# A change to a kernel

A Trainium2 kernel in raw Bass. Each change is traced through the code before it is run; then its result is given, and at the end why.

## The inputs

From the reference program:

~~~python
kernel_name = 'mk_dlrm_tower_d1_rec_r8_d8b130'
~~~

The reference program's inputs, by name, type and shape:

~~~text
dense_ctx: float32 [1024, 16]
ids: int32 [1024, 24]
tbl_0: float32 [125000, 16]
tbl_1: float32 [1250, 16]
tbl_2: float32 [1000, 16]
tbl_3: float32 [1000, 16]
tbl_4: float32 [1000, 16]
tbl_5: float32 [125000, 16]
tbl_6: float32 [12500, 16]
tbl_7: float32 [1250, 16]
tbl_8: float32 [1250, 16]
tbl_9: float32 [1000, 16]
tbl_10: float32 [125000, 16]
tbl_11: float32 [12500, 16]
tbl_12: float32 [125000, 16]
tbl_13: float32 [1000, 16]
tbl_14: float32 [12500, 16]
tbl_15: float32 [1000, 16]
tbl_16: float32 [1250, 16]
tbl_17: float32 [1000, 16]
tbl_18: float32 [125000, 16]
tbl_19: float32 [1250, 16]
tbl_20: float32 [1000, 16]
tbl_21: float32 [1000, 16]
tbl_22: float32 [1250, 16]
tbl_23: float32 [1250, 16]
W_top1: float32 [208, 512]
b_top1: float32 [512]
W_top2: float32 [512, 256]
b_top2: float32 [256]
W_top3: float32 [256, 1]
L0_rec_W0: float32 [576, 64]
L0_rec_W1: float32 [1536, 64]
L0_rec_W2: float32 [1536, 64]
~~~

## The kernel

This version passes the check below. Parts that the changes do not touch are left out, as marked.

~~~python
from contextlib import ExitStack
import concourse.bass as bass
from concourse import mybir
F32 = mybir.dt.float32
ALU = mybir.AluOpType
ACT = mybir.ActivationFunctionType
AX = mybir.AxisListType
BATCH, F, D, H, DENSE = 1024, 24, 16, 64, 16
M1, M2 = 512, 256
TILE_ROWS = 128
TILES = BATCH // TILE_ROWS
# ... lines 12 to 21 stand in the diff
NP2 = NI * NJ
J3 = F // 2 + 1
# ... lines 24 to 47 stand in the diff
    HOT = [(k, c) for k in range(SETS) for c in range(chunks[k])]
    ctx = ExitStack()
    with ctx:
        def sb(name, shape, dt=F32):
            return ctx.enter_context(nc.sbuf_tensor(name, shape, dt))
        def bank(name):
            return ctx.enter_context(nc.psum_tensor(name, [128, 512], F32))
# ... lines 55 to 67 stand in the diff
        wt2_sb = sb("wt2_sb", [128, M1 // 128, M2])
        wt3_sb = sb("wt3_sb", [128, M2 // 128])
        bt1_sb = sb("bt1_sb", [128, M1 // 128])
        bt2_sb = sb("bt2_sb", [128, M2 // 128])
# ... lines 72 to 99 stand in the diff
        ps_g = [bank(f"ps_g{q}") for q in range(2)]
        ps_x0 = bank("ps_x0")
        ps_x0r = ps_x0
        ps_tower = bank("ps_tower")
        ps_small = [ps_g, ps_x2]
        ids_in = sem("ids_in")
        small_rows_in = sem("small_rows_in")
        small_in = [sem(f"small_in{k}") for k in range(SETS)]
        small_ids_in = [sem(f"small_ids_in{k}") for k in range(SETS)]
# ... lines 109 to 148 stand in the diff
        block = ctx.enter_context(nc.Block())
        @block.gpsimd
# ... lines 151 to 174 stand in the diff
            sp.dma_start(small_rows_sb[:, :], small_rows).then_inc(small_rows_in, 16)
            for k in range(SETS):
                src = small_ids[k:k + 1, :].to_broadcast([CR, FR * TILE_ROWS])
                sp.dma_start(small_ids_sb[k][:, :], src).then_inc(small_ids_in[k], 16)
                at = slice(sum(chunks[:k]), sum(chunks[:k + 1]))
                sp.dma_start(small_sb[:, at, :, :], small_tables[:, at, :, :]).then_inc(small_in[k], 16)
# ... lines 181 to 276 stand in the diff
        @block.vector
        def _(dve):
            dve.wait_ge(small_rows_in, 16)
# ... lines 280 to 296 stand in the diff
                .then_inc(w0_ready, 1)
            def by_d(x):
# ... lines 299 to 352 stand in the diff
        def _(pe):
# ... lines 354 to 360 stand in the diff
                for i in range(NI):
                    last = turn_x0_part(t, i)
                last.then_inc(x0_turned, 1)
# ... lines 364 to 383 stand in the diff
                pe.wait_ge(x2_copied, u + 1)
                after(pe, x2r_copied, u)
                for k in range(KB):
                    last = nc.tensor.transpose(ps_x2r[:, 128 * k:128 * (k + 1)],
                                               x2_sb[:, 128 * k:128 * (k + 1)], id_sb[:, :])
                last.then_inc(x2_turned, 1)
            def turn_x0_blocks(u, tiles_turned):
                pe.wait_ge(blocks_ready, u + 1)
                pe.wait_ge(x0_copied, tiles_turned)
                after(pe, diag_ready, u)
# ... lines 394 to 410 stand in the diff
                    pe.wait_ge(g_copied, 2 * W * (g + 1))
                    after(pe, y_ready, g)
                for j in js:
                    for q in range(2):
                        last = mm(ps_tower[H * (1 - q):H * (2 - q), 0:GQ], w2_sb[:, j, :],
                                  G[:, j, GQ * q:GQ * (q + 1)], j == 0, j == F // 2 - 1)
                if js[-1] == F // 2 - 1:
                    last.then_inc(z3_summed, 1)
            def sum_h1(g, m, banks=(ps_tower,)):
                if m == 0:
                    pe.wait_ge(z12_ready, 4 * (g + 1))
# ... lines 422 to 424 left out
                ps = banks[m % len(banks)][:, 0:GROWS]
                mm(ps, wt1a_sb[:, 128 * m:128 * (m + 1)], z1_dense[:, :], True, False)
                mm(ps, wt1b_sb[:, 128 * m:128 * (m + 1)], z23[:, :], False, True).then_inc(h1_summed, 1)
            def sum_h2(g, m, banks=(ps_tower,)):
# ... lines 429 to 431 left out
                for k in range(M1 // 128):
                    last = mm(banks[m % len(banks)][:, 0:GROWS], wt2_sb[:, k, 128 * m:128 * (m + 1)],
                              h1[k][:, :], k == 0, k == M1 // 128 - 1)
                last.then_inc(h2_summed, 1)
            def sum_y(g):
                pe.wait_ge(h2_ready, M2 // 128 * (g + 1))
                for k in range(M2 // 128):
                    last = mm(ps_tower[0:1, 0:GROWS], wt3_sb[:, k:k + 1], h2[k][:, :], k == 0, k == M2 // 128 - 1)
                last.then_inc(y_summed, 1)
            def tower(g, w, n):
                if w == 0 and n in (8, 9, 10):
                    at = 4 * (n - 8)
                    sum_z3(g, range(at, at + F // 6))
# ... lines 445 to 447 left out
                    sum_h1(g, 3)
                if (w, n) == (2, 8):
                    sum_h2(g, 0)
                if (w, n) == (3, 2):
# ... lines 452 to 480 stand in the diff
                if c == 0:
                    pe.wait_ge(small_in[k], 16)
                pe.wait_ge(hot_ready, n + 1)
                for f in range(FR):
                    g, half = f % 4, f // 4
# ... lines 486 to 512 stand in the diff
            for m in range(M2 // 128):
                sum_h2(GROUPS - 1, m, (ps_tower, ps_x0))
            sum_y(GROUPS - 1)
        @block.scalar
        def _(act):
# ... lines 518 to 576 stand in the diff
                    after(act, z12_ready, 4 * g)
                at = GQ * q + ROWS_Q * w
                nc.scalar.copy(
                    G[:, :, at:at + ROWS_Q].rearrange("p j (k b) -> p k j b", b=RB),
                    ps_g[q][:, 0:KB * J3 * RB].rearrange("p (k j b) -> p k j b", k=KB, j=J3))\
                    .then_inc(g_copied, 1)
            def copy_z12(g):
                act.wait_ge(z1_ready, W * (g + 1))
                act.wait_ge(g_copied, 2 * W * (g + 1))
# ... lines 586 to 593 stand in the diff
                act.wait_ge(z3_summed, g + 1)
                for q in range(2):
                    nc.scalar.copy(z23[H:2 * H, GQ * q:GQ * (q + 1)], ps_tower[H * (1 - q):H * (2 - q), 0:GQ])\
                        .then_inc(z3_ready, 1)
            def relu_h1(g, m, banks=(ps_tower,)):
                act.wait_ge(h1_summed, M1 // 128 * g + m + 1)
                if m == 0:
                    after(act, h2_summed, M2 // 128 * g)
                nc.scalar.activation(h1[m][:, :], banks[m % len(banks)][:, 0:GROWS], ACT.Relu, bias=bt1_sb[:, m:m + 1])\
                    .then_inc(h1_ready, 1)
            def relu_h2(g, m, banks=(ps_tower,)):
                act.wait_ge(h2_summed, M2 // 128 * g + m + 1)
                if m == 0:
                    after(act, y_summed, g)
                nc.scalar.activation(h2[m][:, :], banks[m % len(banks)][:, 0:GROWS], ACT.Relu, bias=bt2_sb[:, m:m + 1])\
# ... lines 609 to 644 stand in the diff
                    relu_h1(g - 1, 2)
                if towers and w == 2:
                    relu_h2(g - 1, 0)
                if towers and w == 3:
                    copy_y(g - 1)
            def copy_small(k):
                act.wait_ge(hot_used, sum(chunks[:k + 1]))
                for g in range(4):
# ... lines 653 to 659 stand in the diff
            act.wait_ge(x0_copied, 1)
# ... lines 661 to 684 stand in the diff
                relu_h1(GROUPS - 1, m, (ps_tower, ps_x0))
            for m in range(M2 // 128):
                relu_h2(GROUPS - 1, m, (ps_tower, ps_x0))
            copy_y(GROUPS - 1)
def kernel(**inputs):
# ... lines 690 to 693 left out
    a = {k: np.asarray(v) for k, v in inputs.items()}
    rows = [a[f"tbl_{f}"].shape[0] for f in range(F)]
    by_size = sorted(range(F), key=lambda f: rows[f])
# ... lines 697 to 703 stand in the diff
        at = cr * sum(chunks[:k])
        for n, f in enumerate(fs):
            small_tables[n, at:at + rows[f]] = a[f"tbl_{f}"]
    ids = a["ids"][:, order]
    w0 = a["L0_rec_W0"].reshape(F, F, H)[order][:, order]
    w0a = np.zeros((HR, FR, NI, H), w0.dtype)
    w0b = np.zeros((HR, FR, NI, H), w0.dtype)
    for i in range(NI):
        for g in range(HR):
# ... lines 713 to 719 stand in the diff
        "dense_t": a["dense_ctx"].reshape(GROUPS, W, 2, ROWS_Q, DENSE).transpose(4, 0, 2, 1, 3).reshape(DENSE, BATCH),
        "ids": ids.reshape(TILES, 128, F).transpose(1, 0, 2).reshape(128, TILES * F),
        "small_ids": ids[0:TILE_ROWS, FR:].transpose(1, 0).reshape(SETS, FR * TILE_ROWS),
        "small_tables": small_tables.reshape(FR, sum(chunks), cr, D).transpose(2, 1, 0, 3),
# ... lines 724 to 730 stand in the diff
        "bt1": a["b_top1"].reshape(M1 // 128, 128).transpose(1, 0),
        "wt2": a["W_top2"].reshape(M1 // 128, 128, M2).transpose(1, 0, 2),
        "bt2": a["b_top2"].reshape(M2 // 128, 128).transpose(1, 0),
        "wt3": a["W_top3"].reshape(M2 // 128, 128).transpose(1, 0),
        "ident": np.eye(128, dtype=np.float32),
        "mask": np.tile(np.eye(RB, dtype=np.float32), (128 // RB, 1)),
    }
    for f in range(F):
# ... lines 739 to 741 left out
    ap = {k: nc.dram_tensor(k, v.shape, mb.dt.from_np(v.dtype), kind="ExternalInput").ap()
          for k, v in arrays.items()}
    out = nc.dram_tensor("y", (1, BATCH), F32, kind="ExternalOutput").ap()
    cin_tower(nc, ap["dense_t"], ap["ids"], [ap[f"tbl_{f}"] for f in order],
              ap["small_ids"], ap["small_tables"], ap["small_rows"], chunks, ap["w0a"], ap["w0b"],
              ap["w1"], ap["w2"], (ap["wt1_z1_dense"], ap["wt1_z2_z3"]), ap["bt1"], ap["wt2"], ap["bt2"],
              ap["wt3"], ap["ident"], ap["mask"], out)
    y = run_bass_kernel_spmd(nc, [arrays], core_ids=[0]).results[0]["y"]
    return y.reshape(GROUPS, 2, W, ROWS_Q).transpose(0, 2, 1, 3).reshape(BATCH, 1)
~~~

## The check

Each version is built for the chip and then run in the instruction-level simulator with its race detector on. The run must end, and the outputs must be finite and agree with the reference within bounds. A version can fail by a data race, a semaphore race, a deadlock, NaN or inf, wrong values, a read of memory that it has not written, or a refusal by the build. The simulator fills memory that was never written with NaN and refuses most reads of bytes that still belong to an earlier tile. The race detector takes semaphore waits and drains, with what follows from them, as order. Queue order serves between TensorE's matmuls and transposes, except in the row-tile case below; on another engine it does not order a compute instruction's write after an earlier compute instruction's read, whatever the distance. It also counts as data races, when nothing orders them, two engines on one PSUM bank and 32-partition quadrant, reads included; two matmuls from different row tiles of one tiling mode into one bank and quadrant; and two Pool instructions in which different Q7 cores both read or both write the same 16 partitions, the cores being counted from each operand's start partition. A wait on an engine's compute instruction covers its earlier compute instructions. Most reads of SBUF or PSUM bytes last written under another tensor's name are refused, padding included.

## Change 1, to the kernel above

~~~diff
--- before.py
+++ after.py
@@ -12,10 +12,10 @@
 UNITS = 2 * TILES
 W = 4
 GROUPS = UNITS // W
-COLS = TILE_ROWS * D // 2
+ROWS_U = TILE_ROWS // 2
+COLS = ROWS_U * D
 HALF = COLS // 2
 RB = 8
-ROWS_U = TILE_ROWS // 2
 KB = HALF // 128
 FR, HR = 8, 16
 NI, NJ = F // FR, H // HR
@@ -24,24 +24,23 @@
 ROWS_Q = KB * RB
 GQ = W * ROWS_Q
 GROWS = 2 * GQ
-NHALF = 2
-LOADED = [slice(0, 64), slice(64, 128), slice(0, 128)]
 QUARTERS = 4
+SHIFT = ROWS_U // QUARTERS
+PAD = SHIFT * (QUARTERS - 1)
 SETS = 2
 ZR = 5
-BEFORE = 2
-SLOT = [("x2", n) for n in range(BEFORE)] + [("x1", i) for i in range(NI)] + \
-       [("x2", n) for n in range(BEFORE, NP2)]
+AS = 3
 WARM = (20, 40, 10, 8, 40)
-LAST_SLOT = [s for s in SLOT if s[0] == "x2"]
 X0_STORES = 16 * 3
-PER_SLOT = len(SLOT)
-POS = {s: n for n, s in enumerate(SLOT)}
-assert PER_SLOT % ZR == 0
+PER_SLOT = NI + NP2
 def diag_block(k):
     return QUARTERS * (k % 2) + k // 2
-def made(u, what):
-    return NI + PER_SLOT * u + POS[what] + 1
+def made_x1(u, i):
+    return i + 1 if u == 0 else NI + PER_SLOT * (u - 1) + i + 1
+def made_x2(u, n):
+    return NI + PER_SLOT * u + (NI if u + 1 < UNITS else 0) + n + 1
+def uses(u):
+    return u // 2 + 1
 def cin_tower(nc, dense_t, ids, tables, small_ids, small_tables, small_rows, chunks, w0a, w0b, w1, w2, wt1, bt1, wt2, bt2, wt3, ident, mask, out):
     x0_dram = nc.dram_tensor("x0_scratch", [TILES, 2, F + FR, COLS], F32, kind="Internal").ap()
     CR = small_tables.shape[0]
@@ -55,13 +54,12 @@
         def sem(name):
             return ctx.enter_context(nc.semaphore(name))
         ids_sb = sb("ids_sb", [128, TILES * F], mybir.dt.int32)
-        ids_tile = sb("ids_tile", [128, F], mybir.dt.int32)
         id_sb = sb("id_sb", [128, 128])
         mask_sb = sb("mask_sb", [128, RB])
         w0_sb = sb("w0_sb", [128, NI, H])
         w0m_sb = sb("w0m_sb", [128, NI, H])
         w0s_sb = sb("w0s_sb", [128, NI, H])
-        w1_sb = sb("w1_sb", [128, NP2, H])
+        w1_sb = sb("w1_sb", [128, NI, NJ, H])
         w2_sb = sb("w2_sb", [128, F // 2, H])
         wt1a_sb = sb("wt1a_sb", [H + DENSE, M1])
         wt1b_sb = sb("wt1b_sb", [2 * H, M1])
@@ -72,28 +70,27 @@
         small_sb = sb("small_sb", [CR, len(HOT), FR, D])
         small_rows_sb = sb("small_rows_sb", [CR, max(chunks)])
         small_ids_sb = [sb(f"small_ids_sb{k}", [CR, FR * TILE_ROWS], mybir.dt.int32) for k in range(SETS)]
-        small_ids_f32 = [sb(f"small_ids_f32_{k}", [CR, FR * TILE_ROWS]) for k in range(SETS)]
         x0_small = [[sb(f"x0_small{k}{g}", [D, FR // 4, TILE_ROWS]) for g in range(4)] for k in range(SETS)]
-        x0_rows = sb("x0_rows", [128, F * D])
+        x0_rows = [sb(f"x0_rows{p}", [128, F * D]) for p in range(2)]
         x0_cols = sb("x0_cols", [128, NI, TILE_ROWS])
+        x0_shift = [sb(f"x0_shift{e}", [128, PAD + COLS]) for e in range(2)]
         x0_blocks = sb("x0_blocks", [128, 2, 128])
-        A = [[sb(f"A{e}{i}", [128, COLS]) for i in range(NI)] for e in range(2)]
+        A = [[sb(f"A{a}{i}", [128, COLS]) for i in range(NI)] for a in range(AS)]
         B = [[sb(f"B{e}{j}", [128, COLS]) for j in range(NJ)] for e in range(2)]
         C = [sb(f"C{i}", [128, COLS]) for i in range(NI)]
         Z = [sb(f"Z{r}", [128, COLS]) for r in range(ZR)]
-        x0_unit = [sb(f"x0_unit{e}", [128, COLS // 4]) for e in range(2)]
-        x1_sb = sb("x1_sb", [128, HALF])
+        x1_sb = [sb(f"x1_sb{e}", [128, HALF]) for e in range(2)]
         x2_sb = sb("x2_sb", [128, HALF])
         x2_rows = sb("x2_rows", [128, KB, 128])
-        x0_diag = [sb(f"x0_diag{e}", [128, 2 * KB, 2, J3, RB]) for e in range(2)]
+        x0_diag = [sb(f"x0_diag{e}", [128, 2 * KB, 2 * J3, RB]) for e in range(2)]
         G = sb("G", [128, J3, GROWS])
         z1_q = sb("z1_q", [128, BATCH // 2])
-        dense_sb = sb("dense_sb", [DENSE, BATCH])
+        dense_y = sb("dense_y", [2 * DENSE + 1, BATCH])
+        dense_sb, y_sb = dense_y[0:DENSE, :], dense_y[2 * DENSE:2 * DENSE + 1, :]
         z1_dense = sb("z1_dense", [H + DENSE, GROWS])
         z23 = sb("z23", [128, GROWS])
         h1 = [sb(f"h1_{m}", [128, GROWS]) for m in range(M1 // 128)]
         h2 = [sb(f"h2_{m}", [128, GROWS]) for m in range(M2 // 128)]
-        y_sb = sb("y_sb", [1, BATCH])
         ps_x2 = [bank(f"ps_x2{e}") for e in range(2)]
         ps_x1 = bank("ps_x1")
         ps_x2r = bank("ps_x2r")
@@ -109,40 +106,30 @@
         gathered = [sem(f"gathered{i}") for i in range(NI)]
         ident_in, mask_in, w0_in, w1_in, tower_in = (sem(n) for n in (
             "ident_in", "mask_in", "w0_in", "w1_in", "tower_in"))
-        A_in = [[sem(f"A_in{e}{i}") for i in range(NI)] for e in range(2)]
+        A_in = [[sem(f"A_in{a}{i}") for i in range(NI)] for a in range(AS)]
         B_in = [[sem(f"B_in{e}{j}") for j in range(NJ)] for e in range(2)]
         C_in = [sem(f"C_in{i}") for i in range(NI)]
-        C_early = [sem(f"C_early{i}") for i in range(1, NI)]
-        x0_unit_in = [sem(f"x0_unit_in{e}") for e in range(2)]
+        x0_shift_in = [sem(f"x0_shift_in{e}") for e in range(2)]
         x0_stored, y_stored = sem("x0_stored"), sem("y_stored")
         part_stored = [sem(f"part_stored{i}") for i in range(NI)]
         small_stored = sem("small_stored")
-        ids_ready = sem("ids_ready")
-        gathers_begun = sem("gathers_begun")
-        x0_turned = sem("x0_turned")
-        hot_used = sem("hot_used")
-        z_used = sem("z_used")
-        x2_turned, x0r_turned = sem("x2_turned"), sem("x0r_turned")
-        g_summed = sem("g_summed")
+        x0_turned, hot_used, z_used, x2_turned, x0r_turned, g_summed = (sem(n) for n in (
+            "x0_turned", "hot_used", "z_used", "x2_turned", "x0r_turned", "g_summed"))
         z3_summed, h1_summed, h2_summed, y_summed = (sem(n) for n in (
             "z3_summed", "h1_summed", "h2_summed", "y_summed"))
         x0_copied, x1_copied, x2_copied, x2r_copied = (sem(n) for n in (
             "x0_copied", "x1_copied", "x2_copied", "x2r_copied"))
         small_copied = sem("small_copied")
         blocks_ready, diag_ready, g_copied = sem("blocks_ready"), sem("diag_ready"), sem("g_copied")
-        A_ready = sem("A_ready")
         z12_ready, z3_ready, h1_ready, h2_ready, y_ready = (sem(n) for n in (
             "z12_ready", "z3_ready", "h1_ready", "h2_ready", "y_ready"))
-        z_ready = sem("z_ready")
-        z1_ready = sem("z1_ready")
-        w0_ready = sem("w0_ready")
-        small_ids_ready, hot_ready = sem("small_ids_ready"), sem("hot_ready")
-        diag_fixed = sem("diag_fixed")
+        z_ready, z1_ready, w0_ready = sem("z_ready"), sem("z1_ready"), sem("w0_ready")
+        hot_ready, diag_fixed = sem("hot_ready"), sem("diag_fixed")
         def after(engine, semaphore, count):
-            if not isinstance(count, int) or count > 0:
+            if count > 0:
                 engine.wait_ge(semaphore, count)
-        def store_small(engine, k, e, stored, groups=range(4)):
-            for g in groups:
+        def store_small(engine, k, e, stored):
+            for g in range(4):
                 engine.wait_ge(small_copied, 2 * (4 * k + g + 1))
                 v = x0_dram[0:1, e, FR * (k + 1) + g:FR * (k + 2):4, :].rearrange("t f (d b) -> (t d) f b", d=D)
                 engine.dma_start(v, x0_small[k][g][:, :, ROWS_U * e:ROWS_U * (e + 1)]).then_inc(stored, 16)
@@ -151,24 +138,17 @@
         def _(pool):
             pool.dma_start(ids_sb[:, :], ids).then_inc(ids_in, 16)
             pool.wait_ge(ids_in, 16)
-            def gather(ids_of, f):
+            def gather(t, f):
                 pool.indirect_dma_start(
-                    out=x0_rows[:, f * D:(f + 1) * D], out_offset=None, in_=tables[f],
-                    in_offset=bass.IndirectOffsetOnAxis(ap=ids_of[:, f:f + 1], axis=0),
+                    out=x0_rows[t % 2][:, f * D:(f + 1) * D], out_offset=None, in_=tables[f],
+                    in_offset=bass.IndirectOffsetOnAxis(ap=ids_sb[:, t * F + f:t * F + f + 1], axis=0),
                 ).then_inc(gathered[f // FR], 16)
             for f in range(FR):
-                gather(ids_sb, f)
-            for f in [*range(FR, F), *range(FR)]:
-                if f == 0:
-                    pool.wait_ge(x0_turned, 1)
-                gather(ids_sb[:, F:2 * F], f)
-            with pool.Fori(2, TILES) as t:
-                pool.wait_ge(x0_turned, t)
-                pool.tensor_copy(ids_tile[:, :], ids_sb[:, bass.ds(t * F, F)]).then_inc(ids_ready, 1)
-                pool.wait_ge(ids_ready, t - 1)
-                pool.sem_inc(gathers_begun, 1)
+                gather(0, f)
+            for t in range(1, TILES):
+                after(pool, x0_turned, t - 1)
                 for f in range(F):
-                    gather(ids_tile, f)
+                    gather(t, f)
         @block.sync
         def _(sp):
             sp.dma_start(id_sb[:, :], ident).then_inc(ident_in, 16)
@@ -181,96 +161,80 @@
             sp.dma_start(w0_sb[:, :, :], w0a).then_inc(w0_in, 16)
             sp.dma_start(w0m_sb[:, :, :], w0b).then_inc(w0_in, 16)
             sp.dma_start(mask_sb[:, :], mask).then_inc(mask_in, 16)
-            sp.dma_start(w1_sb[:, :, :], w1).then_inc(w1_in, 16)
+            sp.dma_start(w1_sb[:, :, :, :], w1).then_inc(w1_in, 16)
+            def load_a(u, i):
+                src = x0_dram[u // 2:u // 2 + 1, u % 2, FR * i:FR * (i + 1), :]
+                sp.dma_start(A[u % AS][i][:, :], src.to_broadcast([HR, FR, COLS])).then_inc(A_in[u % AS][i], 16)
+            def load_c(u, i):
+                src = x0_dram[u // 2:u // 2 + 1, u % 2, FR * i:FR * i + HR, :].rearrange("t f c -> (t f) c")
+                sp.dma_start(C[i][:, :], src.unsqueeze(1).to_broadcast([HR, FR, COLS])).then_inc(C_in[i], 16)
+            def load_b(u, j):
+                for q in range(2):
+                    src = x1_sb[u % 2][H * q + j:H * (q + 1):NJ, :].unsqueeze(1)
+                    sp.dma_start(B[u % 2][j][:, HALF * q:HALF * (q + 1)], src.to_broadcast([HR, FR, HALF]))\
+                        .then_inc(B_in[u % 2][j], 16)
+            def load_shift(u):
+                src = x0_dram[u // 2:u // 2 + 1, u % 2, :, :].rearrange("t f c -> (t f) c")
+                for h in range(QUARTERS):
+                    at = PAD - SHIFT * h
+                    sp.dma_start(x0_shift[u % 2][h:128:QUARTERS, at:at + COLS], src).then_inc(x0_shift_in[u % 2], 16)
+            store_small(sp, 0, 1, small_stored)
+            sp.wait_ge(part_stored[1], 16 * 4)
+            load_a(0, 1)
+            sp.wait_ge(part_stored[0], 32)
+            load_a(0, 0)
+            load_c(0, 0)
+            sp.wait_ge(part_stored[2], 16 * 4)
+            load_c(0, 1)
+            load_a(0, 2)
+            load_c(0, 2)
+            store_small(sp, 1, 1, small_stored)
+            load_a(1, 0)
+            sp.wait_ge(small_stored, 16 * 4 * SETS)
+            load_a(1, 1)
+            load_a(1, 2)
+            sp.wait_ge(x1_copied, 1)
+            load_b(0, 0)
+            for i in range(NI):
+                sp.wait_ge(z_ready, made_x1(0, i))
+                load_c(1, i)
+            for j in range(1, NJ):
+                load_b(0, j)
+            load_shift(0)
+            load_shift(1)
             for dst, src in ((w2_sb[:, :, :], w2), (wt1a_sb[:, :], wt1[0]), (wt1b_sb[:, :], wt1[1]),
                              (wt2_sb[:, :, :], wt2), (wt3_sb[:, :], wt3), (bt1_sb[:, :], bt1),
                              (bt2_sb[:, :], bt2), (dense_sb[:, :], dense_t)):
                 sp.dma_start(dst, src).then_inc(tower_in, 16)
-            def load_a(t, e, i):
-                src = x0_dram[bass.ds(t, 1), e, FR * i:FR * (i + 1), :]
-                p = LOADED[i]
-                sp.dma_start(A[e][i][p, :], src.to_broadcast([(p.stop - p.start) // FR, FR, COLS]))\
-                    .then_inc(A_in[e][i], 16)
-            def load_c(t, e, i):
-                src = x0_dram[bass.ds(t, 1), e, FR * i:FR * i + HR, :].rearrange("t f c -> (t f) c")
-                sp.dma_start(C[i][:, :], src.unsqueeze(1).to_broadcast([HR, FR, COLS])).then_inc(C_in[i], 16)
-            def load_c_half(i, h, loaded):
-                at = FR * (i + h)
-                src = x0_dram[0:1, 0, at:at + FR, :].rearrange("t f c -> (t f) c")
-                sp.dma_start(C[i][64 * h:64 * (h + 1), :], src.unsqueeze(1).to_broadcast([HR // 2, FR, COLS]))\
-                    .then_inc(loaded, 16)
-            def load_b(u, e, js=range(NJ)):
+            def next_a(u):
+                sp.wait_ge(x0_stored, X0_STORES * (u // 2))
+                for i in range(NI):
+                    if u >= AS:
+                        sp.wait_ge(z_ready, made_x2(u - AS, NP2 - NI + i))
+                    load_a(u, i)
+            def next_b(u):
                 sp.wait_ge(x1_copied, u + 1)
-                for j in js:
-                    for q in range(2):
-                        src = x1_sb[H * q + HR * j:H * q + HR * (j + 1), :].unsqueeze(1)
-                        sp.dma_start(B[e][j][:, HALF * q:HALF * (q + 1)], src.to_broadcast([HR, FR, HALF]))\
-                            .then_inc(B_in[e][j], 16)
-            def load_x0_unit(t, e):
-                src = x0_dram[bass.ds(t, 1), e, :, :]
-                v = src.rearrange("t f (d h b) -> h (t f) d b", d=D, h=QUARTERS)
-                sp.dma_start(x0_unit[e][:, :], v).then_inc(x0_unit_in[e], 16)
-            store_small(sp, 0, 1, small_stored)
-            sp.wait_ge(part_stored[1], 16 * 4)
-            load_a(0, 0, 1)
-            load_c_half(1, 0, C_early[0])
-            sp.wait_ge(part_stored[0], 32)
-            load_a(0, 0, 0)
-            load_c(0, 0, 0)
-            store_small(sp, 1, 0, part_stored[2], (2, 3))
-            load_c_half(2, 1, C_early[1])
-            sp.wait_ge(part_stored[2], 16 * 4)
-            load_c_half(1, 1, C_in[1])
-            load_c_half(2, 0, C_in[2])
-            load_a(0, 0, 2)
-            store_small(sp, 1, 1, small_stored)
-            load_a(0, 1, 0)
-            sp.wait_ge(small_stored, 16 * 4 * SETS)
-            load_a(0, 1, 1)
-            sp.wait_ge(z_ready, 1)
-            load_c(0, 1, 0)
-            load_a(0, 1, 2)
-            load_b(0, 0, (0, 1))
-            sp.wait_ge(z_ready, NI)
-            load_c(0, 1, 1)
-            load_c(0, 1, 2)
-            load_b(0, 0, (2, 3))
-            load_x0_unit(0, 0)
-            load_x0_unit(0, 1)
-            def load_c_next(t, e, i):
-                sp.wait_ge(z_ready, made(2 * t + e - 2, ("x1", i)))
-                load_c(t, e, i)
-            def load_a_next(t, e, i):
-                sp.wait_ge(z_ready, made(2 * t + e - 2, ("x2", NJ * (i + 1) - 1)))
-                load_a(t, e, i)
-            def load_x0_unit_next(t, e):
-                sp.wait_ge(blocks_ready, 2 * t + e - 1)
-                load_x0_unit(t, e)
-            def load_unit(t, e):
-                if e == 0:
-                    sp.wait_ge(x0_stored, X0_STORES * t)
+                for j in range(NJ):
+                    if u >= 2:
+                        sp.wait_ge(z_ready, made_x2(u - 2, NI * j + NI - 1))
+                    load_b(u, j)
+            def next_c(u):
                 for i in range(NI):
-                    load_c_next(t, e, i)
-                load_b(2 * t + e - 1, 1 - e)
-                load_a_next(t, e, 0)
-                load_a_next(t, e, 1)
-                load_a_next(t, e, 2)
-                load_x0_unit_next(t, e)
-            sp.wait_ge(x0_stored, X0_STORES)
-            load_a_next(1, 0, 0)
-            load_c_next(1, 0, 0)
-            load_c_next(1, 0, 1)
-            load_b(1, 1, (0, 1))
-            load_a_next(1, 0, 1)
-            load_c_next(1, 0, 2)
-            load_a_next(1, 0, 2)
-            load_b(1, 1, (2, 3))
-            load_x0_unit_next(1, 0)
-            load_unit(1, 1)
-            with sp.Fori(2, TILES) as t:
-                for e in range(2):
-                    load_unit(t, e)
-            load_b(UNITS - 1, 1)
+                    sp.wait_ge(z_ready, made_x1(u - 1, i))
+                    load_c(u, i)
+            def next_shift(u):
+                sp.wait_ge(blocks_ready, u - 1)
+                load_shift(u)
+            for u in range(UNITS):
+                if 0 < u < UNITS - 2:
+                    next_a(u + 2)
+                if u + 1 < UNITS:
+                    next_b(u + 1)
+                if u == 0:
+                    next_a(2)
+                if u + 2 < UNITS:
+                    next_c(u + 2)
+                    next_shift(u + 2)
             sp.wait_ge(y_ready, GROUPS)
             sp.dma_start(out, y_sb[:, :]).then_inc(y_stored, 16)
             sp.wait_ge(y_stored, 16)
@@ -280,17 +244,15 @@
             for n, (k, c) in enumerate(HOT):
                 if c == 0:
                     dve.wait_ge(small_ids_in[k], 16)
-                    nc.vector.tensor_copy(small_ids_f32[k][:, :], small_ids_sb[k][:, :]).then_inc(small_ids_ready, 1)
-                    dve.wait_ge(small_ids_ready, k + 1)
                 if n >= ZR:
                     dve.wait_ge(hot_used, n - ZR + 1)
-                nc.vector.tensor_scalar(Z[n % ZR][0:CR, :], small_ids_f32[k][:, :], small_rows_sb[:, c:c + 1],
+                nc.vector.tensor_scalar(Z[n % ZR][0:CR, :], small_ids_sb[k][:, :], small_rows_sb[:, c:c + 1],
                                         None, ALU.is_equal).then_inc(hot_ready, 1)
             dve.wait_ge(mask_in, 16)
             for e in range(2):
                 for k in range(2 * KB):
-                    nc.vector.tensor_copy(x0_diag[e][:, k, 0, J3 - 1, :], mask_sb[:, :])
-                last = nc.vector.memset(x0_diag[e][:, :, 1, J3 - 1, :], 0.0)
+                    nc.vector.tensor_copy(x0_diag[e][:, k, F, :], mask_sb[:, :])
+                last = nc.vector.memset(x0_diag[e][:, :, F + 1, :], 0.0)
             last.then_inc(diag_fixed, 1)
             dve.wait_ge(w0_in, 32)
             nc.vector.tensor_tensor(w0s_sb[:, :, :], w0_sb[:, :, :], w0m_sb[:, :, :], ALU.add)\
@@ -299,54 +261,38 @@
                 return x[:, :].rearrange("p (d q b) -> p q d b", d=D, q=2)
             def by_q(x):
                 return x[:, :].rearrange("p (q d b) -> p q d b", d=D, q=2)
-            def product(s):
+            def cross1(u, i):
+                s = made_x1(u, i) - 1
+                dve.wait_ge(A_in[u % AS][i], 16 * (u // AS + 1))
+                dve.wait_ge(C_in[i], 16 * (u + 1))
                 after(dve, z_used, s - ZR + 1)
-            def cross1(u, t, e, i, s, r):
-                if i < NHALF:
-                    dve.wait_ge(A_ready, NHALF * u + i + 1)
-                else:
-                    dve.wait_ge(A_in[e][i], 16 * (t + 1))
-                dve.wait_ge(C_in[i], 16 * (u + 1))
-                product(s)
-                nc.vector.tensor_tensor(by_q(Z[r]), by_d(A[e][i]), by_d(C[i]), ALU.mult)\
+                nc.vector.tensor_tensor(by_q(Z[s % ZR]), by_d(A[u % AS][i]), by_d(C[i]), ALU.mult)\
                     .then_inc(z_ready, 1)
-            def cross2(t, e, n, s, r):
-                i, j = n // NJ, n % NJ
+            def cross2(u, n):
+                s, j, i = made_x2(u, n) - 1, n // NI, n % NI
                 if i == 0:
-                    dve.wait_ge(B_in[e][j], 32 * (t + 1))
-                product(s)
-                nc.vector.tensor_tensor(by_q(Z[r]), by_d(A[e][i]), by_q(B[e][j]), ALU.mult)\
+                    dve.wait_ge(B_in[u % 2][j], 32 * uses(u))
+                after(dve, z_used, s - ZR + 1)
+                nc.vector.tensor_tensor(by_q(Z[s % ZR]), by_d(A[u % AS][i]), by_q(B[u % 2][j]), ALU.mult)\
                     .then_inc(z_ready, 1)
             def sum_x1(u):
                 dve.wait_ge(x1_copied, u + 1)
                 nc.vector.tensor_reduce(
-                    z1_q[:, bass.ds(u * ROWS_Q, ROWS_Q)],
-                    x1_sb[:, :].rearrange("p (d b) -> p b d", d=D), AX.X, ALU.add)\
+                    z1_q[:, u * ROWS_Q:(u + 1) * ROWS_Q],
+                    x1_sb[u % 2][:, :].rearrange("p (d b) -> p b d", d=D), AX.X, ALU.add)\
                     .then_inc(z1_ready, 1)
-            def slot(t, e, order):
-                u = 2 * t + e
-                for pos, (kind, n) in enumerate(order):
-                    s = NI + PER_SLOT * u + pos
-                    r = (NI + pos) % ZR
-                    if kind == "x1":
-                        cross1(u + 1, t + e, 1 - e, n, s, r)
-                    else:
-                        cross2(t, e, n, s, r)
-                    if pos == 10 and order is SLOT:
-                        sum_x1(u + 1)
             dve.wait_ge(hot_used, len(HOT))
             for i in range(NI):
-                if i > 0:
-                    dve.wait_ge(C_early[i - 1], 16)
-                cross1(0, 0, 0, i, i, i)
+                cross1(0, i)
             sum_x1(0)
-            slot(0, 0, SLOT)
-            slot(0, 1, SLOT)
-            with dve.Fori(1, TILES - 1) as t:
-                slot(t, 0, SLOT)
-                slot(t, 1, SLOT)
-            slot(TILES - 1, 0, SLOT)
-            slot(TILES - 1, 1, LAST_SLOT)
+            for u in range(UNITS):
+                if u + 1 < UNITS:
+                    for i in range(NI):
+                        cross1(u + 1, i)
+                for n in range(NP2):
+                    cross2(u, n)
+                    if n == 4 and u + 1 < UNITS:
+                        sum_x1(u + 1)
         def mm(out, lhsT, rhs, start=True, stop=True):
             return nc.tensor.matmul(out, lhsT, rhs, start=start, stop=stop)
         @block.tensor
@@ -354,7 +300,7 @@
             def turn_x0_part(t, i):
                 pe.wait_ge(gathered[i], 16 * FR * (t + 1 if i == 0 else t))
                 return nc.tensor.transpose(ps_x0[:, 128 * i:128 * (i + 1)],
-                                           x0_rows[:, 128 * i:128 * (i + 1)], id_sb[:, :])
+                                           x0_rows[t % 2][:, 128 * i:128 * (i + 1)], id_sb[:, :])
             def turn_x0(t, spread):
                 pe.wait_ge(x0_copied, t)
                 after(pe, diag_ready, spread)
@@ -364,20 +310,22 @@
             def keep_warm(n):
                 for _ in range(n):
                     nc.tensor.transpose(ps_tower[:, 0:128], id_sb[:, :], id_sb[:, :])
-            def cross1(u, i, s, r):
+            def cross1(u, i):
+                s = made_x1(u, i) - 1
                 if i == 0:
                     after(pe, x1_copied, u)
                 pe.wait_ge(z_ready, s + 1)
                 for q in range(2):
-                    m = mm(ps_x1[H * q:H * (q + 1), :], w0s_sb[:, i, :], Z[r][:, HALF * q:HALF * (q + 1)],
+                    m = mm(ps_x1[H * q:H * (q + 1), :], w0s_sb[:, i, :], Z[s % ZR][:, HALF * q:HALF * (q + 1)],
                            i == 0, i == NI - 1)
                 m.then_inc(z_used, 1)
-            def cross2(u, e, n, s, r):
+            def cross2(u, n):
+                s, j, i = made_x2(u, n) - 1, n // NI, n % NI
                 if n == 0:
                     after(pe, x2_copied, u - 1)
                 pe.wait_ge(z_ready, s + 1)
                 for q in range(2):
-                    m = mm(ps_x2[e][H * q:H * (q + 1), :], w1_sb[:, n, :], Z[r][:, HALF * q:HALF * (q + 1)],
+                    m = mm(ps_x2[u % 2][H * q:H * (q + 1), :], w1_sb[:, i, j, :], Z[s % ZR][:, HALF * q:HALF * (q + 1)],
                            n == 0, n == NP2 - 1)
                 m.then_inc(z_used, 1)
             def turn_x2(u):
@@ -394,17 +342,16 @@
                 for k in range(2):
                     last = nc.tensor.transpose(ps_x0r[:, 128 * k:128 * (k + 1)], x0_blocks[:, k, :], id_sb[:, :])
                 last.then_inc(x0r_turned, 1)
-            def sum_g(u, e, q):
+            def sum_g(u, q):
                 if q == 0:
                     pe.wait_ge(x2r_copied, u + 1)
                     pe.wait_ge(diag_ready, u + 1)
-                if not (isinstance(u, int) and u < 1):
-                    pe.wait_ge(g_copied, 2 * u - 1 + q)
+                after(pe, g_copied, 2 * u - 1 + q)
                 for k in range(KB):
                     for par in range(2):
                         last = mm(ps_g[q][H * par:H * (par + 1), J3 * RB * k:J3 * RB * (k + 1)],
                                   x2_rows[:, k, H * q:H * (q + 1)],
-                                  x0_diag[e][:, diag_block(KB * q + k), par, :, :].rearrange("p j b -> p (j b)"))
+                                  x0_diag[u % 2][:, diag_block(KB * q + k), par:2 * J3:2, :])
                 last.then_inc(g_summed, 1)
             def sum_z3(g, js=range(F // 2)):
                 if js[0] == 0:
@@ -452,29 +399,27 @@
                     sum_h2(g, 1)
                 if (w, n) == (3, 7):
                     sum_y(g)
-            def slot(g, w, order, back=True, front=False, towers=True):
-                t, e = 2 * g + w // 2, w % 2
-                u = W * g + w
-                turned = min(t + 2, TILES) if isinstance(t, int) else t + 2
-                for pos, (kind, n) in enumerate(order):
-                    s = NI + PER_SLOT * u + pos
-                    r = (NI + pos) % ZR
-                    if kind == "x1":
-                        cross1(u + 1, n, s, r)
-                        continue
-                    cross2(u, e, n, s, r)
-                    if back and n == 1:
-                        turn_x2(u - 1)
+            def slot(u):
+                g, w = u // W, u % W
+                if u == W:
+                    pe.wait_ge(tower_in, 16 * 8)
+                if u + 1 < UNITS:
+                    for i in range(NI):
+                        cross1(u + 1, i)
+                if u > 0:
+                    turn_x2(u - 1)
+                for n in range(NP2):
+                    cross2(u, n)
                     if n == 2:
-                        turn_x0_blocks(u, turned)
-                    if back and n in (3, 4):
-                        sum_g(u - 1, 1 - e, n - 3)
-                    if towers:
+                        turn_x0_blocks(u, 1 if u == 0 else min(u // 2 + 2, TILES))
+                    if u > 0 and n in (3, 4):
+                        sum_g(u - 1, n - 3)
+                    if g > 0:
                         tower(g - 1, w, n)
-                    if isinstance(u, int) and u == 0 and n == 1:
-                        turn_x0(1, 0)
-                    if front and e and n == 6:
-                        turn_x0(t + 2, u + 1)
+                    if u == 0 and n == 6:
+                        turn_x0(1, 1)
+                    if u % 2 == 1 and u // 2 + 2 < TILES and n == 6:
+                        turn_x0(u // 2 + 2, u + 1)
             pe.wait_ge(ident_in, 16)
             keep_warm(WARM[0])
             for n, (k, c) in enumerate(HOT):
@@ -486,27 +431,20 @@
                     last = mm(ps_small[k][half][32 * g:32 * g + D, 0:TILE_ROWS], small_sb[:, n, f, :],
                               Z[n % ZR][0:CR, TILE_ROWS * f:TILE_ROWS * (f + 1)], c == 0, c == chunks[k] - 1)
                 last.then_inc(hot_used, 1)
-                if (k, c) == (1, 4):
+                if (k, c) == (1, 2):
                     turn_x0_part(0, 0).then_inc(x0_turned, 1)
             pe.wait_ge(w0_ready, 1)
             keep_warm(WARM[1])
             for i in range(NI):
-                cross1(0, i, i, i)
+                cross1(0, i)
                 keep_warm(WARM[2 + i])
             pe.wait_ge(w1_in, 16)
-            for w in range(W):
-                slot(0, w, SLOT, back=w > 0, front=w in (1, 3), towers=False)
-                if w == 0:
-                    pe.wait_ge(diag_fixed, 1)
-            pe.wait_ge(tower_in, 16 * 8)
-            with pe.Fori(1, GROUPS - 1) as g:
-                for w in range(W):
-                    slot(g, w, SLOT, front=w in (1, 3))
-            for w in range(W):
-                slot(GROUPS - 1, w, LAST_SLOT if w == W - 1 else SLOT)
+            pe.wait_ge(diag_fixed, 1)
+            for u in range(UNITS):
+                slot(u)
             turn_x2(UNITS - 1)
             for q in range(2):
-                sum_g(UNITS - 1, 1, q)
+                sum_g(UNITS - 1, q)
             sum_z3(GROUPS - 1)
             for m in range(M1 // 128):
                 sum_h1(GROUPS - 1, m, (ps_tower, ps_x0))
@@ -518,59 +456,55 @@
             def copy_x0(t):
                 act.wait_ge(x0_turned, t + 1)
                 after(act, x0_stored, X0_STORES * (t - 1))
-                if isinstance(t, int) and t == 1:
+                if t == 1:
                     act.wait_ge(part_stored[0], 32)
                 nc.scalar.copy(x0_cols[:, :, :].rearrange("p i b -> p (i b)"), ps_x0[:, 0:NI * TILE_ROWS])\
                     .then_inc(x0_copied, 1)
             def store_x0_part(t, i, stored):
-                v = x0_dram[bass.ds(t, 1), :, FR * i:FR * (i + 1), :]\
-                    .rearrange("t e f (d b) -> (t f d) e b", d=D)
+                v = x0_dram[t:t + 1, :, FR * i:FR * (i + 1), :].rearrange("t e f (d b) -> (t f d) e b", d=D)
                 src = x0_cols[:, i % NI, :].rearrange("p (e b) -> p e b", e=2)
                 act.dma_start(v, src).then_inc(stored, 16)
             def store_x0(t):
                 act.wait_ge(x0_copied, t + 1)
                 for e in range(2):
-                    v = x0_dram[bass.ds(t, 1), e, 0:F, :].rearrange("t (i f) (d b) -> (t f d) i b", d=D, i=NI)
+                    v = x0_dram[t:t + 1, e, 0:F, :].rearrange("t (i f) (d b) -> (t f d) i b", d=D, i=NI)
                     act.dma_start(v, x0_cols[:, :, ROWS_U * e:ROWS_U * (e + 1)]).then_inc(x0_stored, 16)
                 store_x0_part(t, NI, x0_stored)
-            def complete_a(t, e):
-                for i in range(NHALF):
-                    act.wait_ge(A_in[e][i], 16 * (t + 1))
-                    nc.scalar.copy(A[e][i][LOADED[1 - i], :], A[e][i][LOADED[i], :]).then_inc(A_ready, 1)
-            def order_x0(u, t, e):
-                act.wait_ge(x0_unit_in[e], 16 * (t + 1))
+            def order_x0(u):
+                act.wait_ge(x0_shift_in[u % 2], 16 * QUARTERS * uses(u))
                 after(act, x0r_turned, u)
                 nc.scalar.copy(x0_blocks[:, :, :].rearrange("p k (d b) -> p k d b", d=D),
-                               x0_unit[e][:, :].rearrange("p (d k b) -> p k d b", d=D, k=2))\
+                               x0_shift[u % 2][:, PAD:PAD + COLS].rearrange("p (d c) -> p d c", d=D)[:, :, 0:SHIFT]
+                               .rearrange("p d (k b) -> p k d b", k=2))\
                     .then_inc(blocks_ready, 1)
-            def copy_x1(u, t, e):
-                act.wait_ge(z_used, NI if isinstance(u, int) and u == 0 else made(u - 1, ("x1", NI - 1)))
-                if not (isinstance(u, int) and u < 1):
+            def copy_x1(u):
+                act.wait_ge(z_used, made_x1(u, NI - 1))
+                if u >= 2:
                     for j in range(NJ):
-                        act.wait_ge(B_in[1 - e][j], 32 * (t + e))
-                after(act, z1_ready, u)
-                nc.scalar.copy(x1_sb[:, :], ps_x1[:, :]).then_inc(x1_copied, 1)
-            def copy_x2(u, e, products):
-                act.wait_ge(z_used, products)
+                        act.wait_ge(B_in[u % 2][j], 32 * uses(u - 2))
+                    act.wait_ge(z1_ready, u - 1)
+                nc.scalar.copy(x1_sb[u % 2][:, :], ps_x1[:, :]).then_inc(x1_copied, 1)
+            def copy_x2(u):
+                act.wait_ge(z_used, made_x2(u, NP2 - 1))
                 after(act, x2_turned, u)
                 nc.scalar.copy(x2_sb[:, :].rearrange("p (k d b) -> p k d b", d=D, b=RB),
-                               ps_x2[e][:, :].rearrange("p (d k b) -> p k d b", d=D, b=RB)).then_inc(x2_copied, 1)
+                               ps_x2[u % 2][:, :].rearrange("p (d k b) -> p k d b", d=D, b=RB)).then_inc(x2_copied, 1)
             def copy_x2_rows(u):
                 act.wait_ge(x2_turned, u + 1)
                 after(act, g_summed, 2 * u)
                 nc.scalar.copy(x2_rows[:, :, :].rearrange("p k n -> p (k n)"), ps_x2r[:, :])\
                     .then_inc(x2r_copied, 1)
-            def spread_x0(u, e):
+            def spread_x0(u):
                 act.wait_ge(x0r_turned, u + 1)
                 after(act, g_summed, 2 * (u - 1))
                 for b in range(RB):
                     last = nc.scalar.activation(
-                        x0_diag[e][:, :, :, 0:F // 2, b].rearrange("p k a j -> p k j a"),
-                        ps_x0r[:, 0:256].rearrange("p (k f) -> p k f", f=32)[:, :, 0:F]
-                        .rearrange("p k (j a) -> p k j a", a=2),
+                        x0_diag[u % 2][:, :, 0:F, b].rearrange("p (k h) f -> p k h f", k=2),
+                        ps_x0r[:, 0:256].rearrange("p (k f h) -> p k h f", k=2, h=QUARTERS)[:, :, :, 0:F],
                         ACT.Copy, scale=mask_sb[:, b:b + 1])
                 last.then_inc(diag_ready, 1)
-            def copy_g(u, g, w, q):
+            def copy_g(u, q):
+                g, w = u // W, u % W
                 act.wait_ge(g_summed, 2 * u + q + 1)
                 if w == 0 and q == 0:
                     after(act, z3_summed, g)
@@ -586,8 +520,8 @@
                 after(act, h1_summed, M1 // 128 * g)
                 for q in range(2):
                     nc.scalar.copy(z1_dense[0:H, GQ * q:GQ * (q + 1)],
-                                   z1_q[H * q:H * (q + 1), bass.ds(GQ * g, GQ)]).then_inc(z12_ready, 1)
-                nc.scalar.copy(z1_dense[H:H + DENSE, :], dense_sb[:, bass.ds(GROWS * g, GROWS)])\
+                                   z1_q[H * q:H * (q + 1), GQ * g:GQ * (g + 1)]).then_inc(z12_ready, 1)
+                nc.scalar.copy(z1_dense[H:H + DENSE, :], dense_sb[:, GROWS * g:GROWS * (g + 1)])\
                     .then_inc(z12_ready, 1)
                 nc.scalar.copy(z23[0:H, :], G[0:H, J3 - 1, :]).then_inc(z12_ready, 1)
             def copy_z3(g):
@@ -609,36 +543,39 @@
                     .then_inc(h2_ready, 1)
             def copy_y(g):
                 act.wait_ge(y_summed, g + 1)
-                nc.scalar.copy(y_sb[:, bass.ds(GROWS * g, GROWS)], ps_tower[0:1, 0:GROWS]).then_inc(y_ready, 1)
-            def slot(g, w, back=True, front=False, towers=True, ahead=2):
-                t, e = 2 * g + w // 2, w % 2
-                u = W * g + w
-                if back:
-                    copy_x2(u - 1, 1 - e, made(u - 1, ("x2", NP2 - 1)))
+                nc.scalar.copy(y_sb[:, GROWS * g:GROWS * (g + 1)], ps_tower[0:1, 0:GROWS]).then_inc(y_ready, 1)
+            def slot(u):
+                g, w = u // W, u % W
+                if u == W:
+                    act.wait_ge(tower_in, 16 * 8)
+                towers = g > 0
+                if u > 0:
+                    copy_x2(u - 1)
+                order_x0(u)
+                if u + 1 < UNITS:
+                    copy_x1(u + 1)
+                if u > 0:
                     copy_x2_rows(u - 1)
-                order_x0(u, t, e)
-                if ahead > 0:
-                    copy_x1(u + 1, t + e, 1 - e)
                 if towers and w == 1:
                     relu_h1(g - 1, 0)
                 if towers and w == 2:
                     relu_h1(g - 1, 3)
                 if towers and w == 3:
                     relu_h2(g - 1, 1)
-                spread_x0(u, e)
-                if back:
-                    before = (g - 1, W - 1) if w == 0 else (g, w - 1)
-                    copy_g(u - 1, *before, 0)
-                    copy_g(u - 1, *before, 1)
+                spread_x0(u)
+                if u > 0:
+                    for q in range(2):
+                        copy_g(u - 1, q)
                 if towers and w == 0:
                     copy_z12(g - 1)
                 if towers and w == 1:
                     relu_h1(g - 1, 1)
-                if e == 1 and front:
-                    copy_x0(t + 2)
-                    store_x0(t + 2)
-                if ahead > 1:
-                    complete_a(t + 1, e)
+                if u == 0:
+                    copy_x0(1)
+                    store_x0(1)
+                if u % 2 == 1 and u // 2 + 2 < TILES:
+                    copy_x0(u // 2 + 2)
+                    store_x0(u // 2 + 2)
                 if towers and w == 0:
                     copy_z3(g - 1)
                 if towers and w == 1:
@@ -653,7 +590,7 @@
                     for half in range(2):
                         nc.scalar.copy(x0_small[k][g][:, half, :],
                                        ps_small[k][half][32 * g:32 * g + D, 0:TILE_ROWS]).then_inc(small_copied, 1)
-                store_small(act, k, 0, part_stored[k + 1], range(4) if k == 0 else (0, 1))
+                store_small(act, k, 0, part_stored[k + 1])
             copy_small(0)
             act.wait_ge(x0_turned, 1)
             nc.scalar.copy(x0_cols[:, 0, :], ps_x0[:, 0:TILE_ROWS]).then_inc(x0_copied, 1)
@@ -661,24 +598,14 @@
             store_x0_part(0, 0, part_stored[0])
             store_x0_part(0, NI, part_stored[0])
             copy_small(1)
-            complete_a(0, 0)
-            copy_x1(0, 0, 0)
-            complete_a(0, 1)
-            copy_x0(1)
-            store_x0(1)
+            copy_x1(0)
             act.wait_ge(mask_in, 16)
-            for w in range(W):
-                slot(0, w, back=w > 0, front=w in (1, 3), towers=False)
-            act.wait_ge(tower_in, 16 * 8)
-            with act.Fori(1, GROUPS - 1) as g:
-                for w in range(W):
-                    slot(g, w, front=w in (1, 3))
-            for w in range(W):
-                slot(GROUPS - 1, w, ahead=min(2, W - 1 - w))
-            copy_x2(UNITS - 1, 1, PER_SLOT * UNITS)
+            for u in range(UNITS):
+                slot(u)
+            copy_x2(UNITS - 1)
             copy_x2_rows(UNITS - 1)
             for q in range(2):
-                copy_g(UNITS - 1, GROUPS - 1, W - 1, q)
+                copy_g(UNITS - 1, q)
             copy_z12(GROUPS - 1)
             copy_z3(GROUPS - 1)
             for m in range(M1 // 128):
@@ -697,7 +624,7 @@
     sets = [by_size[:FR], by_size[FR:SETS * FR]]
     order = by_size[SETS * FR:] + sets[0] + sets[1]
     most = [max(rows[f] for f in fs) for fs in sets]
-    cr = max(-(-m // -(-m // 128)) for m in most)
+    cr = 128
     chunks = [-(-m // cr) for m in most]
     small_tables = np.zeros((FR, sum(chunks) * cr, D), np.float32)
     for k, fs in enumerate(sets):
@@ -713,7 +640,7 @@
             w0a[g, :, i] = w0[FR * i:FR * (i + 1), (FR * i + g) % F]
             if g >= FR:
                 w0b[g, :, i] = w0[(FR * i + g) % F, FR * i:FR * (i + 1)]
-    w1 = a["L0_rec_W1"].reshape(F, H, H)[order].reshape(NI, FR, NJ, HR, H).transpose(3, 1, 0, 2, 4)
+    w1 = a["L0_rec_W1"].reshape(F, H, H)[order].reshape(NI, FR, HR, NJ, H).transpose(2, 1, 0, 3, 4)
     w2 = a["L0_rec_W2"].reshape(F, H, H)[order].reshape(F // 2, 128, H).transpose(1, 0, 2)
     wt1 = a["W_top1"]
     arrays = {
@@ -724,7 +651,7 @@
         "small_rows": np.arange(max(chunks) * cr, dtype=np.float32).reshape(max(chunks), cr).transpose(1, 0),
         "w0a": w0a.reshape(128, NI, H),
         "w0b": w0b.reshape(128, NI, H),
-        "w1": w1.reshape(128, NP2, H),
+        "w1": w1.reshape(128, NI, NJ, H),
         "w2": w2,
         "wt1_z1_dense": np.concatenate([wt1[0:H], wt1[3 * H:]], axis=0),
         "wt1_z2_z3": wt1[H:3 * H],
~~~

### Trace

1. Hunks in order.
- Constants: `AS = 3`, `SHIFT = 16`, `PAD = 48`; `made_x1`, `made_x2` and `uses` replace `made`/`POS`.
- SBUF: A has three slots; `x0_rows` and `x1_sb` are doubled; `x0_shift` replaces `x0_unit`; `x0_diag` is flattened; `dense_y` holds dense and y; `ids_tile` and `small_ids_f32` go.
- Semaphores: `A_in` has AS slots, `x0_shift_in` is new; `C_early`, `A_ready`, `ids_ready`, `gathers_begun`, `small_ids_ready` go. `gathered` stays one per part i.
- Pool: loop unrolled, gathers go to `x0_rows[t % 2]`.
- SP: loads reordered and unrolled.
- DVE, PE, ACT: unrolled; cross2 order becomes `j, i = n // NI, n % NI`; `complete_a` removed.
- Host: `cr = 128`, w1 reordered.

2. Space. With COLS = 1024, a [128, COLS] tile is 4096 bytes per partition. A 36864, B 32768, C 12288, Z 20480, `x0_shift` 8576, diag 13312, G 13312, small ids and x0_small 16384; with the rest about 200128 bytes, plus 512 per HOT chunk. The limit is about 212992. HOT's length is not printed. The old `cr` was at most 128 and at least m/ceil(m/128) for each set, so `chunks` does not change. About 25 chunks fit, and nothing printed shows more.

3. Does the numbering agree? cross1(0) takes s = 0..2, cross1(1) s = 3..5, cross2(0) s = 6..17. `made_x1(1, 0)` = 4 and `made_x2(0, 0)` = 7, each s + 1. Middle: `made_x1(8, 0)` = 109, s = 108 = 3 + 15*7. Last: `made_x2(15, 11)` = 3 + 225 + 12 = 240. DVE and PE issue in this order, and `z_used, s - ZR + 1` guards each Z slot. Closed.

4. A slots. `load_a(3, i)` overwrites A[0][i] after `made_x2(0, NP2 - NI + i)`; n = 9 + i is j = 3, the last use of i. The DVE wait `16 * (u // AS + 1)` is 16 for u = 0 and 32 for u = 3. One DMA fills all 128 partitions, so losing `complete_a` leaves no half unwritten. Closed.

5. B and C. `load_b(u, j)` waits for `made_x2(u - 2, NI * j + 2)`, the last use of j two units earlier; its two DMAs give 32 per use. C is reloaded only after `made_x1(u - 1, i)`. `copy_x1(2)` overwrites x1_sb[0] after `B_in[0][j]` reaches 32 and `z1_ready` reaches 1. Full counts in each case, each with no later DMA issued before them. Closed.

6. Is the B source index right? Rows `H*q + j` step 4 are h = 4*hr + j, on partition dim 0 of the DMA. The host's `reshape(NI, FR, HR, NJ, H).transpose(2, 1, 0, 3, 4)` gives the same hr-major layout. Partition steps other than one row bind compute engines; here the stepping is in a DMA's dim 0. Closed.

7. `x0_shift`: partition 4f + h gets the row starting at column 48 - 16h. The read at 48 + 64d + c, c < 16, yields source 64d + c + 16h, row 16h + c of the unit. The largest column read is 48 + 975, and h = 3 writes up to column 1023 inclusive. All written. Reuse waits on `blocks_ready, u - 1`. Closed.

8. Diag: the transposed columns are (k f h); the destination index is 4k + h, which equals `diag_block(n)` with n = 2h + k. `par:2 * J3:2` has 13 entries ending at F (mask) or F + 1 (zero), both written before `diag_fixed`. The moving operand has two free dims of 13*8 = 104, the output's count. Closed.

9. `tensor_scalar` now takes int32 ids directly. The Trainium skill (VectorE) says that integer operands are converted to fp32, exact below 2^24. `dense_y` gives y partition 32, away from dense 0..15. Closed.

10. Start of the run and DRAM. `load_c(0, 0)` follows `part_stored[1]` at 64 and `part_stored[0]` at 32; `load_c(0, 1)` and `load_c(0, 2)` follow `part_stored[2]` at 64. Unit 1's small rows follow `small_stored` at 128. Tile t needs `x0_stored` 48t, and ACT starts each tile's stores after the previous total. Closed.

11. Cycle? SP trip u = 0 waits for `x1_copied` 2: ACT slot 0 needs shift(0), issued earlier. `next_a(2)` needs store 1, which needs PE turn 1 at n = 6, which needs B(0), loaded earlier. Trip u = 2 needs `x0_stored` 96, from ACT slot 1. At trip 13, `next_a(15)` needs tile 7, stored in slot 11. No cycle.

12. Gathers. The write is `out=x0_rows[t % 2]...` with `.then_inc(gathered[f // FR], 16)`; the gate is `after(pool, x0_turned, t - 1)`. The read in PE is after `pe.wait_ge(gathered[i], 16 * FR * (t + 1 if i == 0 else t))`. Tile 0 issues 8 gathers, which can bring `gathered[0]` to 128. For t = 1 the gate count is 0, so `after` emits nothing, and tile 1's first eight gathers go out at once, on the same `gathered[0]`. PE's wait for tile 0 is also 128.

13. Does anything keep tile 1's increments out of that wait? The old code had `if f == 0: pool.wait_ge(x0_turned, 1)` before those eight; it is gone, and `ids_in` is waited on before all gathers. Both tiles can be in flight, so 128 can be made partly of tile 1's increments. The Trainium skill (DMA: Bandwidth & Descriptors) says two DMAs in flight sharing one semaphore let the wait pass before the earlier one has landed, and that queue order does not order completion. Double buffering protects the bytes from overwriting, but not the meaning of the count.

14. It recurs. For t = 4, Pool needs `x0_turned` 3, set by turn 2; turn 3 waits for `gathered[0]` 512 and `gathered[1]` 384. Tile 4's 24 gathers may add to those before the waits pass. For t = 7, turn 6 waits for 896 while tile 7 adds. Only the last turn's total is unambiguous.

15. Remaining: ps_x0 is shared by turn_x0 and turn_x0_blocks. `turn_x0(1, 1)` waits for `diag_ready` 1, and `turn_x0_blocks(1, 2)` for `x0_copied` 2, which covers ACT's reads. `tower_in` is waited for by PE and ACT at u == W, before weights, biases or dense are used. Closed.

16. Weighing. The one finding is `gathered`: the first PE wait on it can be met by increments of two tiles. It is present in the wait graph on every run and is the first met. A stale read of `x0_rows` would follow from it, so a data race report is the second possibility. If the race detector accepts the Pool queue's completions as ordered, the version would pass, as the other accesses close. The forecast is a semaphore race at PE's wait for tile 0's gathers.

Verdict before the run: it fails with a semaphore race (chance of passing: 36 in 100).

### Result

The version failed with a semaphore race.

~~~text
SemaphoreRace: PE (I-1953) waits for semaphore $106 gathered0 >= 128, which can be met by Pool (I-56) (incremented it to 16), Pool (I-59) (incremented it to 32), Pool (I-62) (incremented it to 48), Pool (I-65) (incremented it to 64), Pool (I-68) (incremented it to 80), Pool (I-71) (incremented it to 96), Pool (I-74) (incremented it to 112), Pool (I-77) (incremented it to 128) and also by Pool (I-80) (incremented it to 144), Pool (I-83) (incremented it to 160), Pool (I-86) (incremented it to 176), Pool (I-89) (incremented it to 192), Pool (I-92) (incremented it to 208), Pool (I-95) (incremented it to 224), Pool (I-98) (incremented it to 240), Pool (I-101) (incremented it to 256): on hardware the wait may pass after either.
~~~

## Trying a fix

Steps 12 to 14 found this fault: PE (I-1953) is tile 0's wait for 128 on gathered0, I-56 to I-77 are its gathers, I-80 to I-101 tile 1's. Separate counts by tile parity keep the early gathers; all three parts need them.

~~~diff
--- before.py
+++ after.py
@@ -104,5 +104,5 @@
         small_in = [sem(f"small_in{k}") for k in range(SETS)]
         small_ids_in = [sem(f"small_ids_in{k}") for k in range(SETS)]
-        gathered = [sem(f"gathered{i}") for i in range(NI)]
+        gathered = [[sem(f"gathered{p}{i}") for i in range(NI)] for p in range(2)]
         ident_in, mask_in, w0_in, w1_in, tower_in = (sem(n) for n in (
             "ident_in", "mask_in", "w0_in", "w1_in", "tower_in"))
@@ -143,5 +143,5 @@
                     out=x0_rows[t % 2][:, f * D:(f + 1) * D], out_offset=None, in_=tables[f],
                     in_offset=bass.IndirectOffsetOnAxis(ap=ids_sb[:, t * F + f:t * F + f + 1], axis=0),
-                ).then_inc(gathered[f // FR], 16)
+                ).then_inc(gathered[t % 2][f // FR], 16)
             for f in range(FR):
                 gather(0, f)
@@ -299,5 +299,5 @@
         def _(pe):
             def turn_x0_part(t, i):
-                pe.wait_ge(gathered[i], 16 * FR * (t + 1 if i == 0 else t))
+                pe.wait_ge(gathered[t % 2][i], 16 * FR * (uses(t) if i == 0 else (t + 1) // 2))
                 return nc.tensor.transpose(ps_x0[:, 128 * i:128 * (i + 1)],
                                            x0_rows[t % 2][:, 128 * i:128 * (i + 1)], id_sb[:, :])
~~~

Tile t + 2 is gathered only after x0_turned reaches t + 1, so its increments follow PE's waits for tile t. Part 0 counts t // 2 + 1 uses; parts 1 and 2, which tile 0 skips, count (t + 1) // 2: 1, 1, 2, 2 for tiles 1 to 4. Three more semaphores are a small cost. The risk is a second fault hidden behind the first; the A, B, C, shift and store counts appear ordered. Chance of passing: 83 in 100.

The patched version passed the check.

The run confirms that no wait on `gathered` can now be met by a later tile's increments, and the check finds no second fault; the patched version was not run on a chip. The patch cures the fault. It adds no wait, so two tiles' gathers can still be in flight, and it gives up nothing of the change beyond three more semaphores.

## Why change 1 failed

The Trainium skill's DMA page gives the rule: two DMAs in flight on one semaphore can let a wait pass before the earlier one has landed, seen on trn2 as stale data. Before the change, `pool.wait_ge(x0_turned, 1)` held tile 1's gathers of part 0, which add to the same `gathered[0]`, until PE's wait had passed; tile 1's other gathers went out earlier, on other semaphores. A chip could therefore transpose stale parts of `x0_rows[0]`; this kernel was not run on one.

The trace in hindsight. The forecast was right, and steps 12 and 13 decided it. Step 14's recurrence recounts correctly: Pool starts tile t + 1 after turn t - 1, so turn 7 alone has no later adder. The message names only the wait for tile 0, so the failing run does not test the later ones. Step 2 rested on a length of HOT that it did not work out. The result settles step 16's doubt whether the checker takes Pool's completions as ordered: it does not. The patched version's pass supports the other closures under the simulator.

To carry over. Where the DMAs of two fills can be in flight on one semaphore, as when a buffer is doubled and the gate on its refill is loosened, check that no wait can be met by the later fill's increments. An increment that the wait does not count is safe if it is ordered after the wait or after the increments that the wait counts. Where it is ordered after neither, give each buffer in flight its own semaphore, and let a buffer's refill follow the wait for its last fill.
